# A change to a kernel

A Trainium2 kernel in raw Bass. Each change is traced through the code before it is run; then its result is given, and at the end why.

## The inputs

From the reference program:

~~~python
kernel_name = 'mk_xattn_ffn_d2_seqx_r8_37a8e2'
~~~

The reference program's inputs, by name, type and shape:

~~~text
x: float32 [16, 56, 256]
ctx_1024: float32 [16, 1500, 128]
L0_xattn_Wq: float32 [256, 256]
L0_xattn_bq: float32 [256]
L0_xattn_Wk: float32 [128, 256]
L0_xattn_bk: float32 [256]
L0_xattn_Wv: float32 [128, 256]
L0_xattn_bv: float32 [256]
L0_xattn_Wkv_dca: float32 [128, 512]
L0_xattn_bkv_dca: float32 [512]
L0_xattn_qn_w: float32 [16]
L0_xattn_qn_b: float32 [16]
L0_xattn_kn_w: float32 [16]
L0_xattn_kn_b: float32 [16]
L0_xattn_kn_dca_w: float32 [16]
L0_xattn_kn_dca_b: float32 [16]
L0_xattn_Wo: float32 [256, 256]
L0_xattn_bo: float32 [256]
L0_ffn_input_ids: int32 [4, 128]
L0_ffn_gate_w: float32 [16, 256]
L0_ffn_gate_b: float32 [16]
L0_ffn_W1: float32 [16, 176, 256]
L0_ffn_W3: float32 [16, 176, 256]
L0_ffn_W2: float32 [16, 256, 176]
L0_ffn_Ws1: float32 [176, 256]
L0_ffn_Ws3: float32 [176, 256]
L0_ffn_Ws2: float32 [256, 176]
L1_xattn_Wq: float32 [256, 2048]
L1_xattn_Wk: float32 [128, 2048]
L1_xattn_Wv: float32 [128, 2048]
L1_xattn_Wo: float32 [2048, 256]
L1_xattn_gq: float32 [128]
L1_xattn_gk: float32 [128]
L1_ffn_w_gate: float32 [832, 256]
L1_ffn_w_up: float32 [832, 256]
L1_ffn_w_down: float32 [256, 832]
~~~

## The kernel

This version passes the check below. Parts that the changes do not touch are left out, as marked.

~~~python
from contextlib import ExitStack
import numpy as np
import concourse.bass as bass
from concourse import mybir
F32 = mybir.dt.float32
BF16 = mybir.dt.bfloat16
F32R = mybir.dt.float32r
U32 = mybir.dt.uint32
ALU = mybir.AluOpType
ACT = mybir.ActivationFunctionType
X = mybir.AxisListType.X
P = 128
B, NQ, D = 16, 56, 256
C, H = 128, 16
HQ = H * NQ
HALF = HQ // 2
SEQ, DCA = 1500, 16
NK = 12
# ... lines 19 to 30 left out
RING = 4
# ... lines 32 to 36 left out
def first_splits(nc, g, ctx):
    sb = lambda n, s, d=F32: ctx.enter_context(nc.sbuf_tensor(f"n_{n}", s, d))
    N = lambda n: g.sem(f"n_{n}")
# ... lines 40 to 56 left out
def split_context(pool, g):
    pool.wait_ge(g.yT_in[0], 16)
    pool.tensor_tensor(g.yh[0][:, :], g.yT[0][:, :], g.ones[:, 0:1].broadcast_to([P, SEQ]), ALU.mult).then_inc(g.y_high, 1)
# ... lines 60 to 64 left out
def split_first_weights(dve, g):
# ... lines 66 to 69 left out
    for n, (t, m) in enumerate(((g.kbias, g.bmean), (g.wkv, g.wmean))):
        dve.wait_ge(g.w0_steps, 1 + n)
        dve.scalar_tensor_tensor(out=by_head(t[:, 0:D]), in0=m[:, :, None].broadcast_to([P, H, HD0]),
# ... lines 73 to 81 left out
def phase_keys(nc, g):
    with ExitStack() as ctx:
        sb = lambda n, s, d=F32: ctx.enter_context(nc.sbuf_tensor(f"n_{n}", s, d))
        N = lambda n: g.sem(f"n_{n}")
# ... lines 86 to 100 left out
        scaled, rooted, inverted = N("scaled"), N("rooted"), N("inverted")
# ... lines 102 to 113 left out
        held = lambda b: not isinstance(b, int) or 0 <= b < B
        later = lambda n: not isinstance(n, int) or n > 0
# ... lines 116 to 125 left out
        def _(sp):
            sp.dma_start(g.xbuf[0:E * CAP, :], g.a["empty"]).then_inc(g.empty_out, 16)
            sp.dma_start(g.ypairs[0:2 * T, :], g.a["zeros"]).then_inc(g.empty_out, 16)
            def step(b, i, pair):
# ... lines 130 to 134 left out
                if not isinstance(b, int) or b < B - 2:
# ... lines 136 to 146 left out
        def _(pool):
            def high_y(b, i, pair):
# ... lines 149 to 152 left out
                pool.tensor_tensor(yh[i][:, :], yT[i][:, :], g.ones[:, 0:1].broadcast_to([P, SEQ]), ALU.mult)\
# ... lines 154 to 161 left out
            def step(b, i, pair):
                for j in range(NK):
# ... lines 164 to 175 left out
                    if held(c):
# ... lines 177 to 180 left out
                        pool.tensor_tensor(by_head(khat[0:n, k % KH, :])[:, :, 0:HD0 - 1],
                                           by_head(kb[0:n, k % KB, :])[:, :, 0:HD0 - 1],
                                           rs[0:n, k, :].unsqueeze(2).broadcast_to([n, H, HD0 - 1]), ALU.mult)\
                            .then_inc(k_hat, 1)
                    if not isinstance(b, int) or b < B - 1:
# ... lines 186 to 191 left out
        def _(pe):
            pe.wait_ge(w_split, 2)
            def step(b, i, pair):
                if held(b):
                    pe.wait_ge(y_split, b + 1)
                def squared_heads(j, s):
                    n, unit = rows1(j), 2 * (NK * b + j) + s
                    high, low = yh[i][:, j * P:j * P + n], yl[i][:, j * P:j * P + n]
                    if later(unit - 2):
                        pe.wait_ge(slot_free, unit - 2)
# ... lines 202 to 231 left out
        def _(act):
            def roots(b):
                act.wait_ge(scaled, b + 1)
                act.activation(g.rk[:, b, :, :], g.rk[:, b, :, :], ACT.Sqrt).then_inc(rooted, 1)
            def step(b, i, pair):
                for j in range(NK):
                    def squares(s):
                        n, unit = rows1(j), 2 * (NK * b + j) + s
                        act.wait_ge(prod, unit + 1)
                        if later(unit - 2):
                            act.wait_ge(sq_free, unit - 2)
# ... lines 243 to 251 left out
                    if held(b):
# ... lines 253 to 258 left out
                        if isinstance(b, int) and b == 0 and j == 0:
# ... lines 260 to 275 left out
        def _(dve):
            dve.memset(eps0[:, :], 1e-6).then_inc(set_up, 1)
            dve.memset(g.rk[:, :, NK - 1, :], 1.0).then_inc(set_up, 1)
            dve.memset(v1[1][:, :, :, :], 1.0).then_inc(set_up, 1)
            dve.wait_ge(set_up, 6)
            def scale(b):
                dve.wait_ge(sq_free, 2 * NK * (b + 1))
                dve.tensor_scalar(g.rk[:, b, :, :], g.rk[:, b, :, :], 1.0 / HD1, 1e-5, ALU.mult, ALU.add)\
                    .then_inc(scaled, 1)
            def invert(b, j):
                dve.reciprocal(g.rk[:, b, j:j + 3, :], g.rk[:, b, j:j + 3, :]).then_inc(inverted, 1)
            def step(b, i, pair):
                for j in range(NK):
                    def sums(s):
                        n, unit = rows1(j), 2 * (NK * b + j) + s
                        dve.wait_ge(slot_free, unit + 1)
                        dve.tensor_reduce(g.rk[0:n, b, j, 8 * s:8 * s + 8],
# ... lines 293 to 319 left out
def phase_layernorm(nc, g, name):
    with ExitStack() as ctx:
# ... lines 322 to 331 left out
        def _(dve):
# ... lines 333 to 347 left out
            for n in range(0, 4, 2):
                dve.wait_ge(tr, n + 1)
                dve.tensor_copy(g.xnT[:, 0, n // 2 * HALF:(n // 2 + 1) * HALF], ps[n][:, 0:HALF]).then_inc(copied, 1)
        @block.scalar
        def _(act):
# ... lines 353 to 355 left out
            for n in range(1, 4, 2):
                act.wait_ge(tr, n + 1)
                act.activation(g.xnT[:, 1, n // 2 * HALF:(n // 2 + 1) * HALF], ps[n][:, 0:HALF], ACT.Copy).then_inc(copied, 1)
# ... lines 359 to 367 left out
def phase_queries0(nc, g):
    with ExitStack() as ctx:
        sb = lambda n, s, d=F32: ctx.enter_context(nc.sbuf_tensor(f"q0_{n}", s, d))
        S = lambda n: g.sem(f"q0_{n}")
# ... lines 372 to 376 left out
        in_done = S("in_done")
        q_psum, q_ready, c_psum, c_ready, sq_ready = S("q_psum"), S("q_ready"), S("c_psum"), S("c_ready"), S("sq_ready")
        sum_psum, rooted, inverted = S("sum_psum"), S("rooted"), S("inverted")
        qn_ready, qs_ready = S("qn_ready"), S("qs_ready")
        eps_set, qw_ready, d_psum, high, split, stored = [
            S(n) for n in ("eps_set", "qw_ready", "d_psum", "high", "split", "stored")]
# ... lines 383 to 398 left out
        def _(pe):
            def both(dst, lhs, rhs):
                for n in range(2):
                    mm = pe.matmul(dst[:, n, 0:HALF], lhs, rhs[:, n * HALF:(n + 1) * HALF], start=True, stop=True)
                return mm
            pe.wait_ge(in_done, 48)
            for half in range(2):
                for n in range(2):
                    for k in range(2):
                        mm = pe.matmul(ps[half][:, n, 0:HALF], wqa[:, k, half * P:(half + 1) * P],
                                       g.xnT[:, k, n * HALF:(n + 1) * HALF], start=(k == 0), stop=(k == 1))
# ... lines 410 to 423 left out
        def _(act):
            for half in range(2):
                act.wait_ge(c_psum, half + 1)
                act.activation(v2(sq[half]), ps[2 + half][:, :, 0:HALF], ACT.Square).then_inc(sq_ready, 1)
            high_weights(act, g)
            act.wait_ge(eps_set, 1)
            for half in range(2):
                act.wait_ge(sum_psum, half + 1)
                act.activation(v2(rq[half]), ps[half][:, :, 0:HALF], ACT.Sqrt, scale=1.0 / HD0, bias=eps[:, 0:1])\
                   .then_inc(rooted, 1)
            for half in range(2):
                act.wait_ge(d_psum, half + 1)
                act.activation(v2n(half, 0), ps[2 + half][:, :, 0:HALF], ACT.Copy).then_inc(high, 1)
        @block.vector
        def _(dve):
            dve.memset(eps[:, :], 1e-6).then_inc(eps_set, 1)
            dve.wait_ge(in_done, 48)
            for half in range(2):
                dve.wait_ge(q_psum, half + 1)
                dve.tensor_scalar(v2(qa[half]), ps[half][:, :, 0:HALF], g.cols[:, half, 0:1], None, ALU.add)\
                   .then_inc(q_ready, 1)
            for half in range(2):
                dve.wait_ge(sq_ready, half + 1)
                dve.tensor_copy(v2(qc[half]), ps[2 + half][:, :, 0:HALF]).then_inc(c_ready, 1)
# ... lines 448 to 460 left out
            for half in range(2):
                dve.wait_ge(high, half + 1)
                dve.tensor_tensor(v2n(half, 1), ps[2 + half][:, :, 0:HALF], v2n(half, 0), ALU.subtract)\
                    .then_inc(split, 1)
            split_weights(dve, g)
def phase_dca(nc, g):
    NKD = B * DCA
    GB = 4
    with ExitStack() as ctx:
        sb = lambda n, s, d=F32: ctx.enter_context(nc.sbuf_tensor(f"d_{n}", s, d))
        S = lambda n: g.sem(f"d_{n}")
# ... lines 472 to 485 left out
        y_in, w_in, eps_set, rep_ready = S("y_in"), S("w_in"), S("eps_set"), S("rep_ready")
        k_psum, k_steps, v_var, rooted, kT_psum, kT_ready, km_ready = [
            S(n) for n in ("k_psum", "k_steps", "v_var", "rooted", "kT_psum", "kT_ready", "km_ready")]
        v_psum, v_ready, s_psum, s_max, s_ready, p_ready, p_sum, p_inv, pn_ready = [
            S(n) for n in ("v_psum", "v_ready", "s_psum", "s_max", "s_ready", "p_ready", "p_sum", "p_inv", "pn_ready")]
        pT_psum, pT_ready, o_psum, o_ready = [S(n) for n in ("pT_psum", "pT_ready", "o_psum", "o_ready")]
# ... lines 492 to 501 left out
        def _(pe):
# ... lines 503 to 524 left out
            def scores(n):
                if n >= 2:
                    pe.wait_ge(s_ready, n - 1)
                for k in range(GB):
                    b = GB * n + k
                    for half in range(2):
                        mm = pe.matmul(sc[n % 2][0:NQ, (2 * k + half) * P:(2 * k + half + 1) * P],
                                       g.qs[half][:, b * NQ:(b + 1) * NQ],
                                       km[:, half, b, :, :].rearrange("p h k -> p (h k)"), start=True, stop=True)
                mm.then_inc(s_psum, 1)
            scores(0)
            scores(1)
            for n in range(G):
# ... lines 538 to 548 left out
                if n + 2 < G:
                    scores(n + 2)
# ... lines 551 to 561 left out
        def _(act):
# ... lines 563 to 565 left out
            def exponentials(n):
                act.wait_ge(s_ready, n + 1)
# ... lines 568 to 581 left out
        def _(pool):
            pool.memset(eps[:, :], 1e-6).then_inc(eps_set, 1)
            pool.wait_ge(y_in, 16)
            pool.tensor_copy(yrep[:, :, :, :], ydT[:, :].rearrange("p (b k) -> p b k", b=B).unsqueeze(2)
                             .broadcast_to([P, B, 8, DCA])).then_inc(rep_ready, 1)
        @block.vector
        def _(dve):
            kh = kk[:, :, :].rearrange("p t (h d) -> p (t h) d", d=HD0)
            sh = ksq[:, :, :].rearrange("p t (h d) -> p (t h) d", d=HD0)
            wide = lambda col: col.unsqueeze(2).broadcast_to([P, 2 * H, HD0])
# ... lines 592 to 605 left out
            def masked_values(n):
                dve.wait_ge(v_psum, n + 1)
                dve.tensor_tensor(vm[:, 2 * n:2 * n + 2, :].rearrange("p b (a c) -> p (b a) c", a=2),
                                  pv[:, :].rearrange("p (a c) -> p a c", a=4),
                                  g.blk[:, :].unsqueeze(1).broadcast_to([P, 4, P]), ALU.mult).then_inc(v_ready, 1)
# ... lines 611 to 616 left out
            for half in range(2):
                dve.tensor_tensor(km[:, half, :, :, :],
                                  kT[:, half, :].rearrange("p (b k) -> p b k", b=B).unsqueeze(2).broadcast_to([P, B, 8, DCA]),
                                  g.hmask[:, :].unsqueeze(1).unsqueeze(3).broadcast_to([P, B, 8, DCA]), ALU.mult)\
                   .then_inc(km_ready, 1)
            p3 = lambda n: pr[n % 2][:, :, :, :].rearrange("p b h k -> p (b h) k")
            along = lambda col: col.unsqueeze(2).broadcast_to([NQ, GB * H, DCA])
            def shift(n):
# ... lines 625 to 630 left out
                dve.tensor_tensor(p3(n), s3, along(smax[n % 2][:, :]), ALU.subtract).then_inc(s_ready, 1)
# ... lines 632 to 653 left out
def split_wq(pool, g, c):
    w, high, low = g.wq[c % 2][:, :, :], g.wqh[c % 2][:, :, :], g.wql[c % 2][:, :, :]
    pool.wait_ge(g.wq_in[c % 2], 16 * (c // 2) + 16)
    pool.tensor_tensor(high, w, g.ones[:, 0:1].unsqueeze(1).broadcast_to([P, 2, HC * HD1]), ALU.mult).then_inc(g.wq_high, 1)
    pool.wait_ge(g.wq_high, c + 1)
    pool.tensor_tensor(low, w, high, ALU.subtract).then_inc(g.wq_split, 1)
def phase_queries1(nc, g):
# ... lines 661 to 664 left out
    with ExitStack() as ctx:
        sb = lambda n, s, d=F32: ctx.enter_context(nc.sbuf_tensor(f"q1_{n}", s, d))
        S = lambda n: g.sem(f"q1_{n}")
# ... lines 668 to 682 left out
        sc_in, wk_in, sc_ready = S("sc_in"), [S("wk_in0"), S("wk_in1")], S("sc_ready")
        x_high, x_split = S("x_high"), S("x_split")
        wk_scaled, wk_high, wk_split = S("wk_scaled"), S("wk_high"), S("wk_split")
        q_psum, squared, summed, rooted, inverted, q_normed = [
            S(n) for n in ("q_psum", "squared", "summed", "rooted", "inverted", "q_normed")]
        qT_psum, q_high, q_low = S("qT_psum"), S("q_high"), S("q_low")
        out_psum, copied, q0_high, q0_split = S("out_psum"), S("copied"), S("q0_high"), S("q0_split")
        lowered, dve_lowered = [S("lowered0"), S("lowered1")], S("dve_lowered")
        block = ctx.enter_context(nc.Block())
        v2 = lambda t, half: t[:, :, half * HALF:(half + 1) * HALF]
# ... lines 693 to 724 left out
        def _(pool):
# ... lines 726 to 729 left out
            def key_weights_of(c):
# ... lines 731 to 733 left out
                pool.tensor_tensor(wkh[c % 2][:, :, :], wk[c % 2][:, :, :], g.ones[:, 0:1].unsqueeze(1).broadcast_to([P, HC, C]),
# ... lines 735 to 757 left out
        def _(pe):
# ... lines 759 to 781 left out
            def back(v, c, h, half):
# ... lines 783 to 788 left out
                dst = po[v % 2][:, 0:HALF]
# ... lines 790 to 800 left out
        def _(act):
# ... lines 802 to 820 left out
            def out(v, c, h, half):
# ... lines 822 to 825 left out
                for t in (qo, qe):
                    act.activation(t[place[n]][:, 8 * half:8 * half + 8, side * NQ:(side + 1) * NQ],
                                   po[v % 2][:, 0:HALF].rearrange("p (b q) -> p b q", q=NQ), ACT.Copy).then_inc(copied, 1)
# ... lines 829 to 841 left out
        def _(dve):
# ... lines 843 to 851 left out
            def normalise(u):
                dve.wait_ge(rooted, u + 1)
                dve.reciprocal(ss[:, u % 4, :], ss[:, u % 4, :]).then_inc(inverted, 1)
                dve.wait_ge(inverted, u + 1)
                if u >= 4:
                    dve.wait_ge(qT_psum, u - 3)
                dve.tensor_tensor(by_head(qn[u % 4]), by_head(pq[u % 4][0:TT, :]),
                                  ss[:, u % 4, :].unsqueeze(2).broadcast_to([TT, HC, HD1]), ALU.mult).then_inc(q_normed, 1)
# ... lines 860 to 881 left out
            for u in range(UNITS + BACK):
                if 0 <= u - 1 < UNITS:
                    normalise(u - 1)
# ... lines 885 to 922 left out
def phase_attention1(nc, g):
    rows = lambda j: P if j < NK - 1 else KR1
    LAG = 5
    SC = 2 * NK
    USES = SC + 2
    SPREAD = 3
    SLOT = 2 * SPREAD + 2
    slot_of = lambda unit: unit + (2 if unit >= SLOT else 0)
# ... lines 931 to 936 left out
    ACT_HALF = range(2, NK, 2)
    od = g.odram
    with ExitStack() as ctx:
# ... lines 940 to 943 left out
        S = [g.S0, sb("S1", [P, NK, HQ])]
# ... lines 945 to 947 left out
        ring = [ctx.enter_context(nc.psum_tensor(f"a1_ring{i}", [P, 512], F32)) for i in range(RING)]
        tb = ctx.enter_context(nc.psum_tensor(f"a1_tb", [P, 512], F32))
        ob = [ctx.enter_context(nc.psum_tensor(f"a1_ob{i}", [P, 512], F32)) for i in range(3)]
        N = lambda n: g.sem(f"a1_{n}")
        one_set = N("one_set")
        s_ready, s_scaled, mx_ready = N("s_ready"), N("s_scaled"), N("mx_ready")
        mT_ready, mT_taken, diag_ready = N("mT_ready"), N("mT_taken"), N("diag_ready")
        mb_psum, mb_ready, shifted = N("mb_psum"), N("mb_ready"), N("shifted")
        p_ready, p_used = N("p_ready"), N("p_used")
        rden_ready, on_ready = N("rden_ready"), N("on_ready")
        oT_ready, oT_copied, stored = N("oT_ready"), N("oT_copied"), g.o_stored
        dve_shifted = N("dve_shifted")
        m_psum, m_copied, act_scaled = N("m_psum"), N("m_copied"), N("act_scaled")
        block = ctx.enter_context(nc.Block())
        from_ = lambda b, least: not isinstance(b, int) or b >= least
        by_act = lambda unit: sum(2 * j + 1 <= unit for j in ACT_HALF)
        def steps(step):
            step(0, 0, 0, True, True, False, False)
            step(1, 0, 1, True, True, True, False)
            yield
            step(B - 2, B // 2 - 1, 0, True, True, True, True)
            step(B - 1, B // 2 - 1, 1, True, False, True, True)
            step(B, B // 2, 0, False, False, True, True)
            step(B + 1, B // 2, 1, False, False, False, True)
        @block.sync
        def _(sp):
            def load_next(b, i):
                if from_(b, 2):
                    sp.wait_ge(s_ready, SC * (b - 1))
                load_split(sp, g, b, i)
                sp.dma_start(Qh[i][:, :].bitcast(F32), g.qhdram[b]).then_inc(ys_in[i], 16)
                sp.dma_start(Ql[i][:, :].bitcast(F32), g.qldram[b]).then_inc(ys_in[i], 16)
            def refill(b, i):
                sp.wait_ge(p_used, NK * (b - 1))
                load_rows(sp, g, b, i)
            for i in range(2):
                sp.wait_ge(g.q_stored[i], 16 * NG)
            load_next(1, 1)
            sp.dma_start(g.wv[:, :, :], g.a["L1_WvT"].rearrange("h d c -> d h c")).then_inc(g.wv_in, 16)
            sp.dma_start(g.M[:, :, :], g.a["L1_Wo"].rearrange("h d n -> d h n")).then_inc(g.wo_in, 16)
            load_next(2, 0)
            with sp.Fori(0, B // 2 - 2) as u:
                for i in range(2):
                    load_next(2 * u + 3 + i, 1 - i)
                    refill(2 * u + 2 + i, i)
            load_next(B - 1, 1)
            refill(B - 2, 0)
            refill(B - 1, 1)
            sp.wait_ge(p_used, NK * (B - 1))
            sp.wait_ge(stored, 16 * (B // 2))
            sp.dma_start(g.ot0, od[0:B // 2].rearrange("b c n -> c b n")).then_inc(g.ot0_in, 16)
        @block.tensor
        def _(pe):
            def step(b, pair, i, front, nxt, back, end):
                def scores(j):
                    n = rows(j)
                    if j == 0:
                        pe.wait_ge(ys_in[i], 64 * pair + (64 if i else 32))
                    first = isinstance(b, int) and b == 0
                    for half in range(2):
                        use = slot_of(2 * j + half)
                        r = (USES * i + use) % RING
# ... lines 1010 to 1020 stand in the diff
                                pe.wait_ge(s_scaled, SC * b + unit + 1 - (by_act(unit) if first else 0))
                        cols = slice(half * HALF, (half + 1) * HALF)
                        dst = ring[r][0:n, 0:HALF]
                        high, low = yh[i][:, j * P:j * P + n], yl[i][:, j * P:j * P + n]
                        pe.matmul(dst, high, Qh[i][:, cols], start=True, stop=False)
                        pe.matmul(dst, high, Ql[i][:, cols], start=False, stop=False)
                        mm = pe.matmul(dst, low, Qh[i][:, cols], start=False, stop=True)
                        mm.then_inc(s_ready, 1)
                def output(bb, j, k_):
                    n = rows(j)
                    pe.wait_ge(p_ready, NK * bb + j + 1)
                    for k, (lo, hi) in enumerate(OI):
                        for q in range(lo, hi):
                            mm = pe.matmul(ob[k][:, (q - lo) * (C + 1):(q - lo + 1) * (C + 1)],
                                           S[k_][0:n, j, q * P:(q + 1) * P], y1[k_][0:n, j, :],
                                           start=(j == 0 and q == lo), stop=(j == NK - 1),
                                           skip_group_check=True)
                    mm.then_inc(p_used, 1)
                def maxima(k):
                    if k:
                        pe.wait_ge(mT_taken, 2 * (b - 1) + 1)
                    else:
                        pe.wait_ge(mx_ready, NK * b)
                        if from_(b, 3):
                            pe.wait_ge(oT_copied, 2 * (b - 2))
                    lo, hi = TI[k]
                    for q in range(lo, hi):
                        mm = pe.transpose(tb[:, (q - lo) * P:(q - lo + 1) * P], mx[1 - i][:, q * P:(q + 1) * P], g.ident[:, :])
                    mm.then_inc(mT_ready, 1)
                def spread():
                    if isinstance(b, int) and b == 1:
                        pe.wait_ge(one_set, 3)
                    for half in range(2):
                        pe.wait_ge(diag_ready, FT * b - (0 if half else FT - TI[0][1]))
                        if front:
                            pe.wait_ge(s_scaled, SC * b + SLOT - 4 + half + 1)
                        pe.matmul(ring[(USES * i + SLOT + half) % RING][:, 0:HALF], ones[:, :],
                                  diag[:, half * HALF:(half + 1) * HALF], start=True, stop=True).then_inc(mb_psum, 1)
                def transposes_out(k):
                    lo, hi = TI[k]
                    pe.wait_ge(on_ready, 3 * (b - 1))
                    if k:
                        pe.wait_ge(oT_copied, 2 * (b - 2) + 1)
                    else:
                        pe.wait_ge(mT_taken, 2 * b if back else 2 * B)
                    for q in range(lo, hi):
                        mm = pe.transpose(tb[:, (q - lo) * P:(q - lo + 1) * P], on[:, q, :], g.ident[:, :])
                    mm.then_inc(oT_ready, 1)
                def weights(lo, hi):
                    for m in range(lo, hi):
                        if m == 0:
                            pe.wait_ge(g.wo_in, 16)
                            pe.wait_ge(g.wv_in, 16)
                        if m >= 3:
                            pe.wait_ge(m_copied, m - 2)
                        for k in range(2):
                            mm = pe.matmul(ob[m % 3][:, k * D:(k + 1) * D], g.wv[:, 2 * m + k, :], g.M[:, 2 * m + k, :],
# ... lines 1078 to 1085 stand in the diff
                        maxima(0)
                    if end and j < LAG:
                        for t in ((NK - LAG - 1 + j,) if j < LAG - 1 else (NK - 2, NK - 1)):
                            output(b - 2, t, i)
                    if back and j == 1:
                        maxima(1)
                    if back and j == SPREAD:
                        spread()
                    if back and j > LAG:
                        if j == LAG + 1:
                            pe.wait_ge(y1_in[1 - i], 32 * (pair + i))
                            if isinstance(b, int) and b == 1:
                                pe.wait_ge(m_copied, NM)
                            if from_(b, 2):
                                pe.wait_ge(on_ready, 3 * (b - 1))
                        output(b - 1, j - LAG - 1, 1 - i)
                    if end and j in (LAG + 1, LAG + 2):
                        transposes_out(j - LAG - 1)
            pe.wait_ge(one_set, 2)
            s = steps(step)
            next(s)
            with pe.Fori(0, B // 2 - 2) as u:
                for i in range(2):
                    step(2 * u + 2 + i, u + 1, i, True, True, True, True)
            for _ in s:
                pass
        @block.vector
        def _(dve):
            for i in range(2):
                dve.memset(y1[i][:, :, C:C + 1], 1.0).then_inc(one_set, 1)
            def shift(b, k, j, by):
                n = rows(j)
                dve.tensor_tensor(S[k][0:n, j, :], S[k][0:n, j, :], by[0:n, :], ALU.subtract).then_inc(dve_shifted, 1)
            def normalise(b):
                for k, (lo, hi) in enumerate(OI):
                    den = ob[k][:, 0:(hi - lo) * (C + 1)].rearrange("p (a n) -> p a n", n=C + 1)
                    ins = dve.reciprocal(rden[:, lo:hi], den[:, :, C])
                ins.then_inc(rden_ready, 1)
                dve.wait_ge(rden_ready, b - 1)
                for k, (lo, hi) in enumerate(OI):
                    den = ob[k][:, 0:(hi - lo) * (C + 1)].rearrange("p (a n) -> p a n", n=C + 1)
                    dve.tensor_tensor(on[:, lo:hi, :], den[:, :, 0:C],
                                      rden[:, lo:hi].unsqueeze(2).broadcast_to([P, hi - lo, C]), ALU.mult)\
                       .then_inc(on_ready, 1)
            def reduced(b, k):
                lo, hi = TI[k]
# ... lines 1132 to 1165 stand in the diff
                        if first:
                            for k in range(2):
                                dve.wait_ge(g.q_stored[k], 16 * NG)
                            dve.tensor_copy(ones[:, :], g.ones[:, :]).then_inc(one_set, 1)
                        dve.wait_ge(s_scaled, SC * b + 4)
                        dve.tensor_tensor(mx[i][:, :], S[i][:, 0, :], S[i][:, 1, :], ALU.max).then_inc(mx_ready, 2)
                    if back and j == 1:
                        reduced(b, 1)
                    if front and j >= 2:
                        dve.wait_ge(s_scaled, SC * b + 2 * j + 2 - (by_act(2 * j + 1) if first else 0))
                        if first and j in ACT_HALF:
                            dve.wait_ge(act_scaled, 8 * (ACT_HALF.index(j) + 1))
                        dve.wait_ge(mx_ready, NK * b + j)
                        dve.tensor_tensor(mx[i][0:n, :], mx[i][0:n, :], S[i][0:n, j, :], ALU.max).then_inc(mx_ready, 1)
                if first:
                    dve.sem_inc(s_scaled, len(ACT_HALF))
            s = steps(step)
            next(s)
            with dve.Fori(0, B // 2 - 2) as u:
                for i in range(2):
                    step(2 * u + 2 + i, u + 1, i, True, True, True, True)
            for _ in s:
                pass
        @block.gpsimd
        def _(pool):
            def step(b, pair, i, front, nxt, back, end):
                last = isinstance(b, int) and b == B
                for j in range(NK):
                    n = rows(j)
                    if back and not (last and j in DVE_LAST) and not (isinstance(b, int) and b == B - 1 and j in DVE_END):
                        if j == 0 or last and j == 1:
                            pool.wait_ge(mb_ready, 2 * b)
                        pool.tensor_tensor(S[1 - i][0:n, j, :], S[1 - i][0:n, j, :], (mb2 if last else mb)[0:n, :], ALU.subtract)\
                            .then_inc(shifted, 1)
            s = steps(step)
            next(s)
            with pool.Fori(0, B // 2 - 2) as u:
                for i in range(2):
                    step(2 * u + 2 + i, u + 1, i, True, True, True, True)
            for _ in s:
                pass
        @block.scalar
        def _(act):
            def step(b, pair, i, front, nxt, back, end):
                ended, last = (isinstance(b, int) and b == v for v in (B - 1, B))
                by_pool = lambda j: j + 1 - sum(k <= j for k in (DVE_LAST if last else DVE_END if ended else ()))
                def scaled(j):
                    n, r = rows(j), slot_of(2 * j + 1) % RING
                    act.wait_ge(s_ready, 2 * j + 2)
                    for h in range(8):
                        act.activation(S[i][0:n, j, HALF + h * NQ:HALF + (h + 1) * NQ], ring[r][0:n, h * NQ:(h + 1) * NQ],
                                       ACT.Copy, scale=g.rk[0:n, b, j, 8 + h:9 + h]).then_inc(act_scaled, 1)
                def weights(lo, hi):
# ... lines 1219 to 1222 left out
                joined = isinstance(b, int) and b == 1
                if isinstance(b, int) and b == 0:
                    for j in ACT_HALF:
                        scaled(j)
# ... lines 1227 to 1229 left out
                if back:
# ... lines 1231 to 1235 left out
                    if from_(b, 2) and not last:
                        act.wait_ge(shifted, NK * (b - 1))
                    for half in range(2):
                        r = (USES * i + SLOT + half) % RING
                        act.wait_ge(mb_psum, 2 * (b - 1) + half + 1)
                        act.activation((mb2 if last else mb)[:, half * HALF:(half + 1) * HALF], ring[r][:, 0:HALF], ACT.Copy)\
                           .then_inc(mb_ready, 1)
                for j in range(NK):
                    n = rows(j)
                    if joined and j in (0, 1):
                        weights(*WEIGHTS[j + 4])
                    if back:
                        if ended and j in DVE_END:
                            act.wait_ge(dve_shifted, DVE_END.index(j) + 1)
                        elif last and j in DVE_LAST:
# ... lines 1251 to 1253 left out
                        act.activation(S[1 - i][0:n, j, :], S[1 - i][0:n, j, :], ACT.Exp).then_inc(p_ready, 1)
                    if end and j in (LAG - 2, LAG - 1):
                        k = j - LAG + 2
                        lo, hi = TI[k]
                        if k == 0 and from_(b, 3):
                            act.wait_ge(stored, 16 * (b - 2))
                        act.wait_ge(oT_ready, 2 * (b - 2) + k + 1)
# ... lines 1261 to 1296 left out
def phase_attention0(nc, g):
    rows = lambda j: P if j < NK - 1 else KR0
# ... lines 1299 to 1303 left out
    with ExitStack() as ctx:
        sb = lambda n, s, d=F32: ctx.enter_context(nc.sbuf_tensor(f"a0_{n}", s, d))
        two = lambda n, s, d=F32: [sb(f"{n}{i}", s, d) for i in range(2)]
        N = lambda n: g.sem(f"a0_{n}")
        kT, qc, v1, octx, kT_in, v_in, qc_in = g.kT, g.qc, g.v1, g.octx, g.kT_in, g.v_in, g.qc_in
        kh, kl = two("kh", [P, 2, SEQ0], F32R), two("kl", [P, 2, SEQ0], F32R)
        QH, QL, QM = [two(n, [P, 2, HALF], F32R) for n in ("QH", "QL", "QM")]
        pr = sb("pr", [P, 4, 2, HALF])
# ... lines 1312 to 1321 left out
        s_ready, p_ready, p_used = N("s_ready"), N("p_ready"), N("p_used")
        o_copied, den_ready, rec_ready, o_ready = N("o_copied"), N("den_ready"), N("rec_ready"), N("o_ready")
        block = ctx.enter_context(nc.Block())
        held = lambda b: not isinstance(b, int) or 0 <= b < B
        later = lambda n: not isinstance(n, int) or n > 0
# ... lines 1327 to 1335 left out
        def _(sp):
            def step(p, i, pair):
                if held(p + 1) and held(p):
                    if later(p):
                        sp.wait_ge(p_used, NK * p)
# ... lines 1341 to 1355 left out
        def _(pe):
# ... lines 1357 to 1383 left out
            def scores(b, i, j):
                n, t = rows(j), NK * b + j
                if j == 0:
                    pe.wait_ge(ql_built, 2 * b + 2)
                    pe.wait_ge(k_low, 3 * b + 3)
                high, low = [m[i][:, :, j * P:j * P + n] for m in (kh, kl)]
                for half in range(2):
                    if j == 0:
                        pe.wait_ge(qm_ready, 2 * b + half + 1)
                    if later(2 * t + half - 2):
                        pe.wait_ge(p_ready, 2 * t + half - 2)
                    dst = sc[(2 * j + half) % 3][0:n, 0:HALF]
                    pe.matmul(dst, high[:, half], QM[i][:, half, :], start=True, stop=False)
                    pe.matmul(dst, high[:, half], QL[i][:, half, :], start=False, stop=False)
                    pe.matmul(dst, low[:, half], QM[i][:, half, :], start=False, stop=True).then_inc(s_ready, 1)
            def products(b, i, pair, j):
                n, t = rows(j), NK * b + j
# ... lines 1401 to 1410 left out
                mm.then_inc(p_used, 1)
# ... lines 1412 to 1423 left out
            def step(p, i, pair):
                for s in range(0, NK, 2):
                    if held(p):
                        scores(p, i, s)
                    groups(p, i, BETWEEN.get(s, ()))
                    if held(p):
                        scores(p, i, s + 1)
# ... lines 1431 to 1444 left out
        def _(act):
            def high(b, i, chunk):
                lo, hi = CHUNKS[chunk]
                act.wait_ge(kT_in, 16 * b + 16)
                if chunk == 0 and later(b - 1):
                    act.wait_ge(s_ready, 2 * NK * (b - 1))
                act.activation(kh[i][:, :, lo:hi], kT[:, :, lo:hi], ACT.Copy).then_inc(k_high, 1)
            def step(p, i, pair):
                for s in range(NK):
                    if held(p):
                        n, t = rows(s), NK * p + s
                        for unit in range(2):
                            act.wait_ge(s_ready, 2 * t + unit + 1)
                            if unit == 0 and later(t - 3):
                                act.wait_ge(p_used, t - 3)
                            act.activation(pr[0:n, s % 4, unit, :], sc[(2 * s + unit) % 3][0:n, 0:HALF], ACT.Exp).then_inc(p_ready, 1)
# ... lines 1461 to 1464 left out
        def _(pool):
# ... lines 1466 to 1469 left out
            def spread(dst, i, n, half):
                return pool.tensor_tensor(dst[i][:, half, :].rearrange("p (h q) -> p h q", h=8),
                                          qc[i][:, 2 * half + n, :].unsqueeze(1).broadcast_to([P, 8, NQ]),
                                          g.hmask[:, :].unsqueeze(2).broadcast_to([P, 8, NQ]), ALU.mult)
# ... lines 1474 to 1479 left out
            def spread_low(b, i, half):
                if half == 0 and later(b - 1):
                    pool.wait_ge(s_ready, 2 * NK * (b - 1))
                spread(QL, i, 1, half).then_inc(ql_built, 1)
            def divide(b):
                pool.wait_ge(rec_ready, b + 1)
                by_round = lambda m: m[:, :].rearrange("p (r q) -> p r q", r=4)
                pool.tensor_tensor(octx[:, :, b, :] if isinstance(b, int) else octx[:, :, bass.ds(b, 1), :][:, :, 0],
# ... lines 1488 to 1507 left out
        def _(dve):
# ... lines 1509 to 1516 left out
            def step(p, i, pair):
                for s in range(0, NK, 2):
                    if s == PV and held(p - 1):
                        dve.wait_ge(p_used, NK * p)
# ... lines 1521 to 1526 left out
                    if s == NK - 2 and held(p + 1):
# ... lines 1528 to 1534 left out
                        dve.scalar_tensor_tensor(out=dm[:, :, :], in0=mcol[:, :].unsqueeze(2).broadcast_to([QP, 8, QP]),
                                                 scalar=-1.0,
                                                 in1=g.ident[0:QP, 0:QP].unsqueeze(1).broadcast_to([QP, 8, QP]),
                                                 op0=ALU.mult, op1=ALU.mult).then_inc(dm_ready, 1)
                    if s == NK - 2 and held(p + 1):
                        b = p + 1
                        if later(b - 1):
                            dve.wait_ge(s_ready, 2 * NK * (b - 1))
                        for half in range(2):
                            dve.wait_ge(mrow, 2 * b + half + 1)
                            dve.tensor_tensor(QM[1 - i][:, half, :], pre[0][:, half, 0:HALF], QH[1 - i][:, half, :], ALU.add)\
# ... lines 1546 to 1550 left out
def phase_project0(nc, g):
    with ExitStack() as ctx:
        sb = lambda n, s, d=F32: ctx.enter_context(nc.sbuf_tensor(f"p0_{n}", s, d))
        N = lambda n: g.sem(f"p0_{n}")
# ... lines 1555 to 1575 left out
        def _(dve):
# ... lines 1577 to 1581 left out
            dve.tensor_tensor(g.x[:, :, :], g.x[:, :, :], bo[:, :].unsqueeze(1).broadcast_to([TT, NT, D]), ALU.add)\
# ... lines 1583 to 1588 left out
def phase_project1(nc, g):
    with ExitStack() as ctx:
        sb = lambda n, s, d=F32: ctx.enter_context(nc.sbuf_tensor(f"p1_{n}", s, d))
        N = lambda n: g.sem(f"p1_{n}")
# ... lines 1593 to 1605 left out
        def _(pe):
            for half in range(2):
                pe.wait_ge(ot_in[half], 16)
                for h in range(H):
                    for dk in range(2):
                        mm = pe.matmul(ps[4 + 2 * half + dk][:, 0:HALF].rearrange("p (b q) -> p b q", b=NB),
# ... lines 1612 to 1630 left out
        def _(dve):
            sum_ternary(dve, g)
            for half in range(2):
                dve.wait_ge(acc_ready, half + 1)
                for dk in range(2):
                    dve.tensor_copy(sumT[:, dk, half * HALF:(half + 1) * HALF], ps[4 + 2 * half + dk][:, 0:HALF])\
# ... lines 1637 to 1643 left out
def phase_moe(nc, g):
    SLOTS = E * CAP
    NOE = 99.0
    with ExitStack() as ctx:
        sb = lambda n, s, d=F32: ctx.enter_context(nc.sbuf_tensor(f"m_{n}", s, d))
        N = lambda n: g.sem(f"m_{n}")
# ... lines 1650 to 1656 left out
        rows = sb("rows", [TT, 2, NT, D + 1])
# ... lines 1658 to 1665 left out
        th = [spare[n][:, T + HALF:T + HALF + FF] for n in range(2)]
        hs, ts = [spare[n][:, 0:T] for n in range(2)], [spare[n][:, T:T + HALF] for n in range(2)]
        yg = rows[:, :, :, 0:D]
# ... lines 1669 to 1684 left out
        from_ = lambda e, least: not isinstance(e, int) or e >= least
# ... lines 1686 to 1691 left out
        at_stage = lambda n, lag: not isinstance(n, int) or lag <= n < E + lag
# ... lines 1693 to 1719 left out
        def _(pool):
            pool.wait_ge(c_in, 16 * 6)
            pool.tensor_copy(rows[:, :, :, D], pair_id[:, :, :]).then_inc(rows_ready, 1)
            pool.tensor_tensor(rows[:, 1, :, 0:D], g.xn[:, :, :], g.ones[0:TT, 0:1].unsqueeze(1).broadcast_to([TT, NT, D]),
# ... lines 1724 to 1727 left out
            for t in range(NT):
                for k in range(2):
                    pool.indirect_dma_start(
                        out=xbuf, out_offset=bass.IndirectOffsetOnAxis(ap=su[:, k * NT + t:k * NT + t + 1], axis=0),
                        in_=rows[:, k, t, :], in_offset=None).then_inc(scattered, 16)
# ... lines 1733 to 1742 left out
        def _(pe):
# ... lines 1744 to 1750 left out
            def shared_part(part):
                m = FB if part else P
                for gu_ in range(2):
                    for half in range(2):
                        for k in range(2):
                            mm = pe.matmul(ps[1 + 2 * gu_ + half][0:m, 0:HALF],
                                           w13[:, E, k, gu_, part * P:part * P + m],
                                           g.xnT[:, k, half * HALF:(half + 1) * HALF], start=(k == 0), stop=(k == 1))
# ... lines 1759 to 1765 left out
            for t in reversed(range(NT - 1)):
                mm = pe.matmul(ps[0][0:TT, (t + 1) * E:NT * E].rearrange("p (t e) -> p t e", e=E), g.ones[0:TT, 0:TT],
                               A[:, t:t + 1, :].broadcast_to([TT, NT - 1 - t, E]), start=False, stop=(t == 0),
# ... lines 1769 to 1780 left out
            at = lambda t, e: t[:, e:e + 1] if isinstance(e, int) else t[:, bass.ds(e, 1)]
            def step(n, pair, i):
                if at_stage(n, 0):
                    pe.wait_ge(x_in[i], 16 * pair + 16)
                    if from_(n, 2):
# ... lines 1786 to 1789 left out
                if at_stage(n, 1):
                    e = n - 1
                    pe.wait_ge(xT_ready, e + 1)
                    if from_(n, 3):
# ... lines 1794 to 1799 left out
                if at_stage(n, 2):
                    e = n - 2
                    pe.wait_ge(h_ready, e + 1)
                    if from_(n, 4):
# ... lines 1804 to 1806 left out
                if at_stage(n, 3):
                    e = n - 3
                    pe.wait_ge(hT_ready, 2 * (e + 1))
                    if from_(n, 5):
# ... lines 1811 to 1824 left out
        def _(act):
            act.activation(rows[:, 0, :, 0:D], g.xn[:, :, :], ACT.Copy).then_inc(rows_ready, 1)
# ... lines 1827 to 1832 left out
            for part in range(2):
                m = FB if part else P
                for half in range(2):
# ... lines 1836 to 1838 left out
                    act.activation(ts[half][0:m, :], ps[1 + half][0:m, 0:HALF], ACT.Tanh, scale=0.5)\
                       .then_inc(sh_tanh, 1)
            def step(n, pair, i):
                if at_stage(n, 1):
                    e = n - 1
                    act.wait_ge(gu_psum, e + 1)
                    if from_(n, 3):
                        act.wait_ge(gated, e - 1)
                    act.activation(th[1 - i][:, :], bGU[1 - i][:, 0:FF], ACT.Tanh, scale=0.5).then_inc(e_tanh, 1)
                if at_stage(n, 2):
                    e = n - 2
                    act.wait_ge(hT_psum, e + 1)
                    if from_(n, 4):
# ... lines 1852 to 1854 left out
                if at_stage(n, 3):
                    e = n - 3
                    act.wait_ge(y_psum, e + 1)
                    if from_(n, 5):
# ... lines 1859 to 1868 left out
        def _(dve):
# ... lines 1870 to 1874 left out
            def bt(col):
                return col.unsqueeze(2).broadcast_to([TT, NT, E])
            def be(row):
                return row.unsqueeze(1).broadcast_to([TT, NT, E])
# ... lines 1879 to 1936 left out
            dve.tensor_tensor(a3(w), a3(w), den[:, :].unsqueeze(1).broadcast_to([TT, 2, NT]), ALU.mult).then_inc(side, 1)
            for part in range(2):
                m = FB if part else P
                for half in range(2):
                    t_ = ts[half][0:m, :]
                    h_ = hs[part][0:m, half * HALF:(half + 1) * HALF]
                    dve.wait_ge(sh_tanh, 2 * part + half + 1)
                    dve.scalar_tensor_tensor(out=h_, in0=t_, scalar=1.0, in1=ps[1 + half][0:m, 0:HALF],
                                             op0=ALU.add, op1=ALU.mult).then_inc(sh_steps, 1)
                    dve.wait_ge(sh_steps, 4 * part + 2 * half + 1)
                    dve.tensor_tensor(h_, h_, ps[3 + half][0:m, 0:HALF], ALU.mult).then_inc(sh_steps, 1)
# ... lines 1948 to 1951 left out
            def step(n, pair, i):
                if at_stage(n, 0):
                    dve.wait_ge(x_in[i], 16 * pair + 16)
                    dve.tensor_copy(slot_pair[:, n:n + 1] if isinstance(n, int) else slot_pair[:, bass.ds(n, 1)],
                                    xe[i][:, D:D + 1]).then_inc(pair_ready, 1)
                    dve.wait_ge(xT_psum, n + 1)
                    if from_(n, 2):
                        dve.wait_ge(gu_psum, n - 1)
                    dve.tensor_copy(xeT[i][:, :], bT[i][:, 0:2 * P]).then_inc(xT_ready, 1)
                if at_stage(n, 1):
                    e = n - 1
                    dve.wait_ge(e_tanh, e + 1)
                    if from_(n, 3):
# ... lines 1965 to 2016 left out
def phase_bitlinear(nc, g):
    with ExitStack() as ctx:
        sb = lambda n, s, d=F32: ctx.enter_context(nc.sbuf_tensor(f"b_{n}", s, d))
        N = lambda n: g.sem(f"b_{n}")
# ... lines 2021 to 2048 left out
        def _(pe):
# ... lines 2050 to 2063 left out
            def tile(t, i, last):
                if not last:
                    if isinstance(t, int) and t == 0:
# ... lines 2067 to 2091 left out
        def _(act):
            def tanh(t, first):
                act.wait_ge(gu_psum, t + 1)
                if first:
# ... lines 2096 to 2109 left out
            for n in range(1, 4, 2):
                act.wait_ge(xT_psum, n + 1)
                act.activation(xqT[:, 1, n // 2 * HALF:(n // 2 + 1) * HALF], turned[n][:, 0:HALF], ACT.Identity,
# ... lines 2113 to 2119 left out
        def _(dve):
# ... lines 2121 to 2143 left out
            for n in range(0, 4, 2):
                dve.wait_ge(xT_psum, n + 1)
                dve.tensor_scalar(xqT[:, 0, n // 2 * HALF:(n // 2 + 1) * HALF], turned[n][:, 0:HALF], MAGIC, None, ALU.subtract)\
                    .then_inc(xT_ready, 1)
            def quantised(t, i):
# ... lines 2149 to 2151 left out
                if not isinstance(t, int) or t >= 2:
# ... lines 2153 to 2168 left out
            def add(t, i):
                dve.wait_ge(d_psum, t + 1)
                dve.wait_ge(h_steps, HS * t + HS)
                xs = g.x[:, t, :] if isinstance(t, int) else g.x[:, bass.ds(t, 1), :][:, 0]
# ... lines 2173 to 2194 left out
def build(nc, a, out):
    with ExitStack() as ctx:
# ... lines 2197 to 2201 left out
        g.rk = sb("rk", [P, B, NK, H])
# ... lines 2203 to 2247 left out
def laid_out(i):
    rows = lambda w: w.reshape(2, P, -1).transpose(1, 0, 2)
# ... lines 2250 to 2269 left out
    a = {
# ... lines 2271 to 2276 left out
        "L0_Wk": wk0, "L0_Wkd": wkd, "L0_Wvd": wvd, "ydT": i["ctx_1024"][:, SEQ - DCA:].transpose(2, 0, 1).reshape(C, B * DCA), "bk0": np.broadcast_to(bk0, (P, D)), "bkd": bkd[None],
        "dif": dif, "sel": sel, "den1": den1, "cols0": cols.transpose(1, 0, 2),
        "L0_Wq": rows(i["L0_xattn_Wq"]),
        "L0_Wv": wv0,
        "bv0": np.stack([bv0.reshape(2, P).T, bvd.reshape(2, P).T], 1), "L0_Wo": rows(i["L0_xattn_Wo"]),
        "L0_WoR": woR.reshape(P, 4, D),
        "bo0": np.broadcast_to(i["L0_xattn_bo"], (TT, D)),
# ... lines 2284 to 2293 left out
    a["gw"] = rows(i["L0_ffn_gate_w"].T)
    a["gb"] = np.broadcast_to(i["L0_ffn_gate_b"], (TT, E))
    a["eid"] = np.broadcast_to(np.arange(E, dtype=np.float32) - 99, (TT, E))
    token = np.arange(NT)[None, None, :] * TT + np.arange(TT)[:, None, None]
    a["WgT"], a["WuT"] = rows(i["L1_ffn_w_gate"].T), rows(i["L1_ffn_w_up"].T)
# ... lines 2299 to 2320 left out
~~~

## The check

Each version is built for the chip and then run in the instruction-level simulator with its race detector on. The run must end, and the outputs must be finite and agree with the reference within bounds. A version can fail by a data race, a semaphore race, a deadlock, NaN or inf, wrong values, a read of memory that it has not written, or a refusal by the build. The simulator fills memory that was never written with NaN and refuses most reads of bytes that still belong to an earlier tile.

## Change 1, to the kernel above

~~~diff
--- before.py
+++ after.py
@@ -1010,11 +1010,10 @@
                         if use < 4:
                             if from_(b, 1):
                                 pe.wait_ge(s_scaled, SC * b - 3 + use)
-                        elif use in (SLOT + 4, SLOT + 5):
-                            if from_(b, 1):
-                                pe.wait_ge(mb_ready, 2 * (b - 1) + use - SLOT - 3)
+                        elif use in (SLOT + 4, SLOT + 5) and not first:
+                            pe.wait_ge(mb_ready, 2 * (b - 1) + use - SLOT - 3)
                         else:
-                            unit = use - 4 if use < SLOT + 4 else use - 6
+                            unit = use - 4 if use < SLOT + 4 else use - 8 if use < SLOT + 6 else use - 6
                             if first and unit % 2 and unit // 2 in ACT_HALF:
                                 pe.wait_ge(act_scaled, 8 * (ACT_HALF.index(unit // 2) + 1))
                             else:
@@ -1078,8 +1077,9 @@
                                            start=True, stop=True)
                         mm.then_inc(m_psum, 1)
                 for j in range(NK):
-                    if front:
+                    if front and j % 2 == 0:
                         scores(j)
+                        scores(j + 1)
                     if isinstance(b, int) and b == 1 and j in WEIGHTS:
                         weights(*WEIGHTS[j])
                     if back and j == 1:
@@ -1132,34 +1132,38 @@
                 dve.wait_ge(mT_ready, 2 * (b - 1) + k + 1)
                 dve.tensor_reduce(mcol[:, lo:hi], tb[:, 0:(hi - lo) * P].rearrange("p (a n) -> p a n", n=P),
                                   X, ALU.max).then_inc(mT_taken, 1)
+            def scaled(b, i, j):
+                n, first = rows(j), isinstance(b, int) and b == 0
+                if from_(b, 2):
+                    dve.wait_ge(p_used, NK * (b - 2) + j + 1)
+                for half in range(1 if first and j in ACT_HALF else 2):
+                    r = (USES * i + slot_of(2 * j + half)) % RING
+                    dve.wait_ge(s_ready, SC * b + 2 * j + half + 1)
+                    rk = g.rk[0:n, b, j, 8 * half:8 * half + 8]
+                    dve.tensor_tensor(
+                        S[i][0:n, j, half * HALF:(half + 1) * HALF].rearrange("p (h q) -> p h q", h=8),
+                        ring[r][0:n, 0:HALF].rearrange("p (h q) -> p h q", h=8),
+                        rk.unsqueeze(2).broadcast_to([n, 8, NQ]), ALU.mult).then_inc(s_scaled, 1)
             def step(b, pair, i, front, nxt, back, end):
                 first, last = (isinstance(b, int) and b == v for v in (0, B))
                 if last:
                     shift(B - 2, i, DVE_END[0], mb)
                 for j in range(NK):
                     n = rows(j)
+                    if end and j == LAG + 1:
+                        dve.wait_ge(p_used, NK * (b - 1))
+                        if from_(b, 3):
+                            dve.wait_ge(oT_ready, 2 * (b - 2))
+                        normalise(b)
                     if last and j == 2:
                         shift(B - 2, i, DVE_END[1], mb)
                         dve.wait_ge(mb_ready, 2 * B)
                     if last and j >= 2:
                         for k in DVE_LAST[0:2] if j == 2 else DVE_LAST[2:] if j == LAG + 1 else ():
                             shift(B - 1, 1 - i, k, mb2)
-                    if end and j == LAG:
-                        dve.wait_ge(p_used, NK * (b - 1))
-                        if from_(b, 3):
-                            dve.wait_ge(oT_ready, 2 * (b - 2))
-                        normalise(b)
-                    if front:
-                        if from_(b, 2):
-                            dve.wait_ge(p_used, NK * (b - 2) + j + 1)
-                        for half in range(1 if first and j in ACT_HALF else 2):
-                            r = (USES * i + slot_of(2 * j + half)) % RING
-                            dve.wait_ge(s_ready, SC * b + 2 * j + half + 1)
-                            rk = g.rk[0:n, b, j, 8 * half:8 * half + 8]
-                            dve.tensor_tensor(
-                                S[i][0:n, j, half * HALF:(half + 1) * HALF].rearrange("p (h q) -> p h q", h=8),
-                                ring[r][0:n, 0:HALF].rearrange("p (h q) -> p h q", h=8),
-                                rk.unsqueeze(2).broadcast_to([n, 8, NQ]), ALU.mult).then_inc(s_scaled, 1)
+                    if front and j % 2 == 0:
+                        scaled(b, i, j)
+                        scaled(b, i, j + 1)
                     if back and j == 1:
                         reduced(b, 0)
                     if front and j == 1:
~~~

### Trace

1. The diff, in order.
- PE `scores`: uses 12 and 13 (`SLOT + 4`, `SLOT + 5`) wait on `mb_ready` only when `not first`. At b = 0 they reach the `else`, with `unit = use - 8`.
- PE loop: `scores(j)` and `scores(j + 1)` are issued together at even j. This touches ring banks, `s_ready`, and their order against `output`, `maxima`, `spread` and `weights`.
- DVE: the scaling code becomes `scaled(b, i, j)`, called for j and j + 1 at even j. It touches `S[i]`, the ring, `p_used`, `s_ready` and `s_scaled`.
- DVE: `normalise(b)` with its waits moves from j = 5 to the head of j = 6 (`LAG + 1`). It touches `ob`, `rden`, `on` and `on_ready`.

2. Ring numbers: NK = 12, SC = 24, USES = 26, SLOT = 8, RING = 4. Units 0..7 are uses 0..7, the spread takes uses 8 and 9, and units 8..23 are uses 10..25. Each use displaces the use four before it. Uses 4..7 wait for units 0..3; uses 10, 11 for units 6, 7; uses 14..25 for `use - 6`, that is 8..19. Across steps, uses 0..3 displace uses 22..25, units 20..23, and wait for `SC * b - 3 + use` = 24b-3..24b. All counts match.

3. Does b = 0 cover uses 12, 13? No spread ran, so banks 0 and 1 last held uses 4, 5, units 4, 5. `use - 8` gives 4 and 5. Unit 4: `by_act(4)` = 0, wait `s_scaled` 5, and DVE's fifth increment is unit 4. Unit 5: 5 // 2 = 2 is in `ACT_HALF`, wait `act_scaled` 8, all eight of ACT's reads of that bank. This is now needed: `scaled(3)` precedes the DVE wait on `act_scaled` in the j = 2 maximum, so `s_scaled` for unit 7 no longer implies ACT's unit 5. The new wait supplies that order.

4. The rest of b = 0: use 10 waits `s_scaled` 7-1 = 6 (units 0..4, 6), and use 11 waits 7. Use 14 waits 9-1 = 8, matching units 0..4, 6, 7, 8; use 15 waits `act_scaled` 16. DVE makes 19 increments; `dve.sem_inc(s_scaled, 5)` follows the last maximum, which waited for 19, and `act_scaled` 40 was waited for at j = 10. The b = 1 waits of 21..24 are met by that one increment only. No semaphore ambiguity appears.

5. Does the spread keep its place? Before, `scores(3)` came at j = 3, then the spread, then `scores(4)`. Now `scores(2)`, `scores(3)` at j = 2, the spread at 3, `scores(4)`, `scores(5)` at 4. Ring order remains 6, 7, 8, 9, 10. The spread waits 24b+5 and 24b+6, increments of `scaled(2)` at DVE j = 2. DVE reaches that after `reduced` 0 and 1, fed by PE `maxima` at j = 1. No cycle.

6. Does `scores(5)`, now ahead of `output(b - 2, 10)` and `(…, 11)`, lock? It waits `mb_ready` 2b-1 and 2b. ACT gives those after `mb_psum` (PE j = 3) and `shifted` 12(b-1), pool work of the step before. None of the printed waits needs PE's j = 4 outputs. ACT's exponentials for b-2 belong to its step b-1, and its `oT_ready` wait there is met by PE's step b-1 at j = 6, 7. At b = 1, PE `weights(*WEIGHTS[4])` comes after `scores(5)`, while ACT takes `WEIGHTS[j + 4]` after the mb copies, so its need comes later too. Lines 1227 to 1235 are left out, so ACT's earlier weight copies are not visible; those for keys below 4 would still be fed before the spread.

7. Does the later `normalise` lock PE j = 6? PE issues `scores(6)` and `scores(7)` first, uses 14..17, waiting for units 8..11. DVE produces these in `scaled(4)`, `scaled(5)` at j = 4, ahead of `normalise`. `normalise` waits `p_used` 12(b-1), met by PE j = 4. PE then waits `on_ready` 3(b-1) and proceeds to `output(b - 1, 0)` and `transposes_out`. The `ob` read still ends before the overwrite, and `on` is protected by `oT_ready` 2(b-2). Closed in both directions.

8. `scaled(j + 1)` and S: `p_used` 12(b-2)+j+1. For j = 0..5 those outputs ran in the previous step. `scaled(6)` and `scaled(7)` need outputs 6 and 7, PE j = 0 and 1; `scaled(10)` and `scaled(11)` need PE j = 4. PE issues them before the matching scores at j = 6 and 10. Rows stay protected from overwrite while PE reads them.

9. Maxima: at j = 1 DVE waits 24b+4, reached by `scaled(1)`. At j >= 2 it waits 24b+2j+2 (less `by_act(2 * j + 1)` at b = 0), and `mx_ready` 12b+j, which is two from j = 1 and one per later step. With `scaled(j + 1)` in flight, the count still implies unit 2j+1 has completed, except at b = 0 for j in `ACT_HALF`, where the wait on `act_scaled` covers it. `mx[i]` was read by PE in step b-1, and DVE has consumed that result through `mT_ready`.

10. Ends: at b = 15, ACT waits for `dve_shifted`, which DVE gives at the start of step 16. DVE must first finish step 15, needing `scores(11)`. PE issues this at j = 10, after outputs 0..3 of b = 14; formerly it came at j = 11, after outputs 0..4. `DVE_END` is left out, but the dependence only became weaker. At b = 16 `normalise` stands ahead of the `DVE_LAST[2:]` shifts at j = 6, formerly j = 5 against j = 6: identical sequence. At b = 17 only `normalise` runs there.

11. Loads: `load_next` depends on `s_ready` totals and `refill` on `p_used` totals; `scores(0)` still waits for `ys_in`, covering `scores(1)`. Operands, shapes and engines are unchanged, and ring reads remain one PSUM tensor input on DVE. The Trainium skill's PSUM page makes any two engines in one bank and quadrant at once an error, so the bank waits decide; they were gone through in steps 2 to 7.

12. Weighing: the riskiest access is the PE write of use 13 at b = 0 over ACT's read of unit 5, closed by `pe.wait_ge(act_scaled, 8 * (ACT_HALF.index(unit // 2) + 1))`. The pairings form no wait cycle on the printed lines. The forecast is a pass, with slight doubt from the hidden ACT lines.

Verdict before the run: it passes the check (chance of passing: 91 in 100).

### Result

The version passed the check. It also gave the right result on a Trainium2 chip.

## Why change 1 passed

A near version failed with a data race:

~~~text
PsumBankConflict: PSUM bank conflict (core 0): PE WRITE(a1_ring1) and the earlier Activation READ(a1_ring1) both use PSUM bank 1, partitions 0-31, and nothing orders them: the earlier instruction is Activation instruction #1786 and engine PE is only synchronized with Activation instructions through #1778.
Prior Instruction I-17986 : ACT Activation out=[dt.float32@p1_S0_set+2632:[[10752, 128], [1, 56]]] in=[dt.float32@a1_ring1_set+392:[[512, 128], [1, 56]], 0, dt.float32@rk_set+47:[[3072, 128], [1, 1]], 0] func=ActivationFunctionType.Copy  update:S[a1_act_scaled]++1
[cut]
~~~

From that version to this one:

~~~diff
--- before.py
+++ after.py
@@ -1011,9 +1011,8 @@
                             if from_(b, 1):
                                 pe.wait_ge(s_scaled, SC * b - 3 + use)
-                        elif use in (SLOT + 4, SLOT + 5):
-                            if from_(b, 1):
-                                pe.wait_ge(mb_ready, 2 * (b - 1) + use - SLOT - 3)
+                        elif use in (SLOT + 4, SLOT + 5) and not first:
+                            pe.wait_ge(mb_ready, 2 * (b - 1) + use - SLOT - 3)
                         else:
-                            unit = use - 4 if use < SLOT + 4 else use - 6
+                            unit = use - 4 if use < SLOT + 4 else use - 8 if use < SLOT + 6 else use - 6
                             if first and unit % 2 and unit // 2 in ACT_HALF:
                                 pe.wait_ge(act_scaled, 8 * (ACT_HALF.index(unit // 2) + 1))
~~~

The weakest place is use 13 at `b == 0`, ring bank 13 % 4 = 1. No spread ran, so use 5 held that bank last: unit 5, which ACT reads in eight slices. The spread's `mb_ready` wait does not apply. In the passing version `unit = use - 8` gives 5, and PE waits `act_scaled` 8; for use 12 it gives unit 4 and `s_scaled` 5.

The near version had no wait for these two uses at `b == 0`. Its message names PE's write of `a1_ring1` against ACT's read at `rk_set+47`: 47 = 2·16 + 15, so j = 2 and head 15, the last of the eight slices. PE was ordered only through #1778, eight instructions before #1786, so none of the eight was covered.

The kernel before the change had no such wait either. There DVE waited `act_scaled` 8 for the j = 2 maximum before it scaled units 6 and 7, so PE's `s_scaled` waits for uses 10 and 11 carried the order. With `scaled(j + 1)` issued first, that is lost.

The rule, no PE write to a bank another engine may still read, comes from the message and the Trainium skill's PSUM page. The near version on a chip: not run.

The trace in hindsight. The forecast was right. Step 3 decided it: it found both the lost indirect order and the new wait, and the near version's message confirms that pair. Step 10 is false in part: "which DVE gives at the start of step 16" holds for `DVE_END[0]` only; the shift of `DVE_END[1]` stands under `last and j == 2`. The change leaves that placement alone. Step 6 rested on left-out lines for the weight copies, and "would still be fed before the spread" was a guess. The pass settles the doubt over those ACT lines for this build, and with it the deadlock questions of steps 5 to 7.

To carry over. When paired issue moves one engine's work ahead of its wait on a third engine, recheck each PSUM bank reuse that relied on that wait indirectly. Check the first trip separately, where a use such as the spread is absent and an older reader still owns the bank.
